# A change to a kernel

A Trainium2 kernel in raw Bass for eight cores. Each change is traced through the code before it is run; then its result is given, and at the end why.

## The inputs

From the reference program:

~~~python
kernel_name = 'mk_flamingo_gated_d2_seqx_r4_c130c2'
~~~

The reference program's inputs, by name, type and shape, before any split over the cores:

~~~text
x: float32 [2, 512, 256]
ctx_1024: float32 [2, 1024, 256]
fside_1x1xSxS2_0: float32 [1, 1, 512, 1024]
mask_BxSxS2_bf1: bool [2, 512, 1024]
g_xattn: float32 [2]
g_ffn: float32 [2]
L0_xattn_wq: float32 [256, 256]
L0_xattn_bq: float32 [256]
L0_xattn_wk: float32 [256, 256]
L0_xattn_bk: float32 [256]
L0_xattn_wv: float32 [256, 256]
L0_xattn_bv: float32 [256]
L0_xattn_wo: float32 [256, 256]
L0_xattn_bo: float32 [256]
L0_ffn_ternary_weight: int32 [256, 256]
L0_ffn_bias: float32 [256]
L0_ffn_act_scale: float32 []
L1_xattn_Wq: float32 [1024, 256]
L1_xattn_Wk: float32 [1024, 256]
L1_xattn_Wv: float32 [1024, 256]
L1_xattn_Wp: float32 [256, 1024]
L1_ffn_gate_w: float32 [1024, 256]
L1_ffn_up_w: float32 [1024, 256]
L1_ffn_down_w: float32 [256, 1024]
L1_ffn_s_in: float32 [1]
L1_ffn_s_in_down: float32 [1]
~~~

## The kernel

This version passes the check below. Parts that the changes do not touch are left out, as marked.

~~~python
from contextlib import ExitStack
import concourse.bass as bass
from concourse import mybir
ALU = mybir.AluOpType
ACT = mybir.ActivationFunctionType
AX = mybir.AxisListType
F32 = mybir.dt.float32
F32R = mybir.dt.float32r
BF16 = mybir.dt.bfloat16
FP8 = mybir.dt.float8e4
U8 = mybir.dt.uint8
U32 = mybir.dt.uint32
I32 = mybir.dt.int32
RMAX = bass.bass_isa.ReduceOp.max
P = 128
CORES = 8
B, SQ, SK, D = 2, 512, 1024, 256
QTILES = SQ // P
DC = D // P
KC = SK // P
HEADS = 16
DIM0, DIM1 = 16, 64
PAIRS = HEADS // 2
FF = 1024
BLK = 16
# ... lines 26 to 39 left out
SUB = 512
# ... lines 41 to 47 left out
L0 = Layer("l0", 4, 32, (range(0, 2), range(2, 4), range(4, 6), range(6, 8)))
L1 = Layer("l1", 2, 64, (range(0, 4), range(4, 8)))
FILL = [[] for _ in range(HEADS)]
TURNS = 6
GU_TURNS = 4
FILL[0].append(("V", 0, 3))
for _tp in range(4):
    FILL[2 + _tp].append(("V", 1, _tp))
    FILL[6 + _tp].append(("V", 2, _tp))
    FILL[10 + _tp].append(("V", 3, _tp))
for _p in range(3, PAIRS):
    for _half in range(2):
        FILL[2 * (_p - 3) + _half + 1].append(("K", _p, _half))
IN_PS_O = {("V", 0, 1), ("V", 0, 3), ("K", 3, 0)}
BESIDE_KEYS = {unit for units in FILL for unit in units if unit[0] == "V" and len(units) > 1}
# ... lines 63 to 76 stand in the diff
LATE = [[unit for unit in units if unit[0] == "K"] for units in FILL]
for _t in (1,):
    MIDST[_t], LATE[_t] = LATE[_t], MIDST[_t]
# ... lines 80 to 87 stand in the diff
    loads = dict(x=x, ctxT=ctxT, mask=mask, fside=fside, cols=cols, wq0=wq0, wk0=wk0, wv0=wv0, wo0=wo0,
                 w_tern=w_tern, wq1=wq1, wk1=wk1, wv1=wv1, wp1=wp1, ident=ident)
    with ExitStack() as st:
        T = {}
        def sb(name, shape, dt=F32, stack=st):
            T[name] = stack.enter_context(nc.sbuf_tensor("t_" + name, shape, dt))
            return T[name]
        sb("ident", [P, P])
        ident_bf = sb("ident_bf", [P, P], BF16)
        x_sb = sb("x", [P, D])
        xn = sb("xn", [P, D])
        xnT = sb("xnT", [P, DC, P])
        sb("rows", [P, sum(n for _, n in ROWS)])
        sb("cols", [P, sum(n for _, n in COLS)])
        part_of = {}
        for tile, parts in (("rows", ROWS), ("cols", COLS)):
# ... lines 104 to 107 left out
        s_both = T["rows"][:, 5:7]
        tg, s_act, s_in_, s_down, bo_sb, bf_sb = (part_of[n] for n, _ in ROWS)
        bk_sb, bq_sb, side_sb, bv_sb = (part_of[n] for n, _ in COLS)
# ... lines 111 to 130 left out
        with ExitStack() as here:
            ctx = sb("ctxT", [P, DC, SK], stack=here)
        ctx_lo = sb("ctx_lo", [P, DC, SK], F32R)
        probs = sb("probs", [P, NB, SK])
        with ExitStack() as here:
            wk1_sb = sb("wk1", [P, DC, HEADS * DIM1], stack=here)
            wv1_sb = sb("wv1", [P, DC, HEADS * DIM1], stack=here)
# ... lines 138 to 144 left out
        fside_sb = sb("fside", [P, SK])
        with ExitStack() as here:
# ... lines 147 to 150 left out
            wq0_sb = sb("wq0", [P, DC, D], stack=here)
            with ExitStack() as inner:
                wk0_sb = sb("wk0", [P, DC, D], stack=inner)
# ... lines 154 to 162 left out
        with ExitStack() as here:
            wq1_sb = sb("wq1", [P, DC, HEADS * DIM1], stack=here)
        pt1 = sb("pt1", [P, 2, L1.side, KC, P])
        with ExitStack() as here:
            pt0 = sb("pt0", [P, 2, L0.side, KC, P], stack=here)
            k0 = sb("k0", [P, PAIRS, SK // 2], F32R, here)
# ... lines 169 to 173 left out
            with ExitStack() as inner:
                wv0_sb = sb("wv0", [P, DC, D], stack=inner)
            wv0_lo = sb("wv0_lo", [P, DC, D], F32R, here)
            wo0_sb = sb("wo0", [P, L0.groups, D], stack=here)
            mask_u8 = sb("mask", [P, SK], U8, here)
# ... lines 179 to 202 left out
        ps_s = st.enter_context(nc.psum_tensor("ps_s", [P, 2, SK], F32))
        ps_t = st.enter_context(nc.psum_tensor("ps_t", [P, 2, 512], F32))
        ps_o = st.enter_context(nc.psum_tensor("ps_o", [P, 512], F32))
        ps_j = st.enter_context(nc.psum_tensor("ps_j", [P, 512], F32))
        def sem(name):
            return st.enter_context(nc.semaphore(name))
        G = {n: sem("s_" + n) for n in (
            "warm", "clock", "q0tokens", "q0four", "wk0part", "wv0hi", "wv0lo", "maskbias", "zeroed", "identbf", "tanh", "var", "sd", "xn", "xnT", "dve",
            "k0", "k0hi", "k0lo", "q0", "q0raw", "q0hi", "q0scaled", "q0lo", "v0act", "v0dve",
            "y0", "res0", "turn_rec", "xint", "turn_int", "xintT", "ff0", "turn_x",
            "k1", "k1hi", "k1lo", "parthi", "parthi1", "ctxlo", "part", "q1", "q1hi", "q1lo", "j", "v1out",
# ... lines 214 to 220 stand in the diff
            for L in (L0, L1)}
        block = st.enter_context(nc.Block())
        def blocks(v):
            return v.rearrange("p (b e) -> p b e", e=BLK)
        def spread(v, n):
            return v.unsqueeze(2).to_broadcast([P, n // BLK, BLK])
        def part_tiles(i):
            name, c, half = PARTS[i]
            cols = slice(half * 512, (half + 1) * 512)
            return [v[:, c, cols] for v in {"ctx": (ctx, ctx_hi, ctx_lo), "wk1": (wk1_sb, wk1_hi, wk1_lo),
                                            "wv1": (wv1_sb, wv1_hi, wv1_lo)}[name]]
        def keys_bank0(c, half):
            return ps_s[:, 0, half * 512:(half + 1) * 512] if c == 0 else (ps_o, ps_j)[half][:, :]
# ... lines 234 to 244 left out
        def turn_bank(L, t, half):
            if L is L1 or t < OWN_BANKS:
                return ps_t[:, half, :], (t - 1, half)
            i = 2 * (t - OWN_BANKS) + half
            bank = (ps_t[:, 0, :], ps_t[:, 1, :], ps_j[:, :])[i % 3]
            if i >= 3:
                return bank, (OWN_BANKS + (i - 3) // 2, (i - 3) % 2)
            return bank, (OWN_BANKS - 1, i) if i < 2 else None
# ... lines 253 to 264 left out
        banks = {"j": ps_j[:, :], "o": ps_o[:, :], "t": ps_t[:, 0, :], "s0": ps_s[:, 1, 0:512], "s1": ps_s[:, 1, 512:1024]}
        def early_bank(p, half):
            return ps_s[:, p, half * 512:(half + 1) * 512] if p < 2 else (ps_j, ps_o)[half][:, :]
        def bank_of(L, unit):
            if unit[0] == "W":
                return ("j", "s0", "s1", "o", "o", "j")[unit[1]]
            if L is L0:
                return "jo"[unit[2] % 2]
            if unit in BESIDE_KEYS:
                return "t"
            return "o" if unit in IN_PS_O else "j"
        @block.sync
# ... lines 277 to 289 stand in the diff
                        for part, (src, made) in enumerate(((k0_hi, "k0hi"), (k0_lo, "k0lo"))):
                            sp.wait_ge(G[made], 2 * c + half + 1)
                            at = 2 * w * half + w * part
                            sp.dma_start(k0[at:at + w, p, :].bitcast(F32),
# ... lines 294 to 303 stand in the diff
                sp.dma_start(w_raw[:, m, :], w_ff[:, m, :]).then_inc(LD[name], 16)
            sp.wait_ge(G["k1hi"], 2 * PAIRS)
            load("wp1")
            sp.wait_ge(G["final"], 1)
            sp.dma_start(out, x_sb[:, :]).then_inc(G["out"], 16)
            sp.wait_ge(G["out"], 16)
        @block.gpsimd
        def _(pool):
            pool.memset(clock[:, :], 1.0).then_inc(G["clock"], 1)
            pool.memset(warm[:, :], 1.0).then_inc(G["warm"], 1)
            pool.memset(v0[:, :, :, :], 0.0).then_inc(G["zeroed"], 1)
            pool.wait_ge(LD["ident"], 16)
            pool.tensor_scalar(ident_bf[:, :], T["ident"][:, :], 1.0, 0.0, ALU.mult, ALU.add
# ... lines 317 to 351 stand in the diff
            pool.wait_ge(G["part"], 2)
            for h in range(2):
                pool.wait_ge(G["q0hi"], 3 + h)
                if h:
                    pool.wait_ge(G["q0lo"], 3)
                hi, lo = (q[:, h, 4:8, :].rearrange("p n q -> p (n q)") for q in (q0_hi, q0_lo))
                pool.tensor_scalar(scaled, q0_raw[:, 512:1024], side_sb[:, h:h + 1], 0.0, ALU.mult, ALU.add
                                   ).then_inc(G["q0scaled"], 1)
                pool.wait_ge(G["q0scaled"], h + 1)
                pool.tensor_tensor(lo, scaled, hi.bitcast(F32), ALU.subtract).then_inc(G["q0lo"], 1)
            pool.wait_ge(G["q0lo"], 4)
            def spread_reciprocals(L, g):
# ... lines 364 to 367 left out
                elif L is L1:
# ... lines 369 to 373 left out
            for g in range(L0.groups):
                for i in SPLIT[g]:
                    split(i)
                spread_reciprocals(L0, g)
            for i in SPLIT[L0.groups]:
                split(i)
# ... lines 380 to 406 left out
        def _(pe):
            def second_keys0(half):
                keys, bank, name = slice(half * 512, (half + 1) * 512), keys_bank0(1, half), "oj"[half]
                free(name)
                former[name] = G["k0lo"], 3 + half
                terms = [(w[:, c, :], k[:, c, keys]) for w, k in (
                    (wk0_hi, ctx_hi), (wk0_lo[:, :, P:D], ctx_hi), (wk0_hi, ctx_lo)) for c in range(DC)]
                pe.wait_ge(G["parthi1" if half else "parthi"], 2)
                for n, (w, k) in enumerate(terms):
                    if n == 2 * DC:
                        context_split(half)
                    mm = pe.matmul(bank, w, k, start=(n == 0), stop=(n == len(terms) - 1))
                mm.then_inc(G["k0"], 1)
            def context_split(half):
                pe.wait_ge(*((G["part"], 2) if half else (G["ctxlo"], 2)))
            def project_values0(tp):
# ... lines 423 to 425 left out
                for i in range(2):
                    keys = slice((2 * tp + i) * P, (2 * tp + i + 1) * P)
                    terms = [(k[:, c, keys], w[:, c, :]) for c in range(DC)
                             for k, w in ((ctx_hi, wv0_hi), (ctx_hi, wv0_lo), (ctx_lo, wv0_hi))]
                    for n, (k, w) in enumerate(terms):
                        mm = pe.matmul(bank[:, i * D:(i + 1) * D], k, w, start=(n == 0),
                                       stop=(n == len(terms) - 1))
                return mm
            def project_keys1(p, half, bank, cols=slice(0, 512)):
                pe.wait_ge(G["part"], 4 if p < PAIRS // 2 else 8)
                keys = slice(half * 512 + cols.start, half * 512 + cols.stop)
                terms = [(w[:, c, p * P:(p + 1) * P], k[:, c, keys]) for c in range(DC)
                         for w, k in ((wk1_hi, ctx_hi), (wk1_hi, ctx_lo), (wk1_lo, ctx_hi))]
                for n, (w, k) in enumerate(terms):
                    mm = pe.matmul(bank[:, cols], w, k, start=(n == 0), stop=(n == len(terms) - 1))
                return mm
            def project_values1(quad, tp, bank, tiles=range(2)):
                pe.wait_ge(G["part"], 6 if quad < 2 else 10)
                cols = slice(quad * D, (quad + 1) * D)
                for i in tiles:
                    keys = slice((2 * tp + i) * P, (2 * tp + i + 1) * P)
                    terms = [(k[:, c, keys], w[:, c, cols]) for c in range(DC)
                             for k, w in ((ctx_hi, wv1_hi), (ctx_hi, wv1_lo), (ctx_lo, wv1_hi))]
                    for n, (k, w) in enumerate(terms):
                        mm = pe.matmul(bank[:, i * D:(i + 1) * D], k, w, start=(n == 0),
                                       stop=(n == len(terms) - 1))
                return mm
            def turn(bank, pieces, eye):
                for i, piece in enumerate(pieces):
                    mm = pe.transpose(bank[:, i * P:(i + 1) * P], piece, eye)
                return mm
# ... lines 457 to 462 left out
            def fill(L, unit):
                kind, n, part = unit
                name = bank_of(L, unit)
                bank = banks[name]
                free(name)
                if L is L0:
                    mm = project_values0(part)
                    former[name] = (G["v0act"], part + 1) if part < 3 else (G["v0dve"], part - 2)
                elif kind == "K":
                    mm = project_keys1(n, part, bank)
                    former[name] = G["k1lo"], 2 * n + part + 1
                elif kind == "W":
                    mm = turned_weights(n, bank)
                    former[name] = G["wturned"], n + 1
                else:
                    mm = project_values1(n, part, bank)
                    former[name] = G["v1out"], 4 * n + part + 1
                mm.then_inc(G["j"], 1)
            def scores0(t):
# ... lines 482 to 488 left out
                for part, q in enumerate((q0_hi, q0_lo)):
                    for half in range(2):
                        rows = slice(half * P // 2, (half + 1) * P // 2)
                        mm = pe.matmul(ps_s[:, t % 2, half * 512:(half + 1) * 512], q[rows, h, p, :], k0[rows, p, :],
                                       start=(part == 0), stop=(part == 1))
                mm.then_inc(s["scores"], 1)
            def scores1(p):
# ... lines 496 to 501 left out
                for half in range(2):
                    cols = slice(half * 512, (half + 1) * 512)
                    for i, (q, k) in enumerate(terms):
                        for h in range(2):
                            rows = slice(h * DIM1, (h + 1) * DIM1)
                            mm = pe.matmul(ps_s[:, h, cols], q[rows, p, :], k[rows, slot, cols], start=(i == 0),
                                           stop=(i == len(terms) - 1))
                mm.then_inc(s["scores"], 1)
            def turn_probs(L, t):
                s = S[L.name]
                pe.wait_ge(s["exp"], t + 1)
                for half in range(2):
# ... lines 514 to 516 left out
                    elif t == 0:
                        pe.wait_ge(G["q1lo"], half + 1)
                    elif before:
# ... lines 520 to 526 left out
            def weigh_values(L, g, chunks):
# ... lines 528 to 530 left out
                if chunks and chunks[0] == 0:
# ... lines 532 to 534 left out
                    elif g and not own:
                        pe.wait_ge(s["attn"], g)
                    elif L is L1:
# ... lines 538 to 546 left out
                for c in chunks or ():
                    for j in range(L.side):
# ... lines 549 to 553 left out
                        mm = pe.matmul(weighed[j * w:(j + 1) * w, :], values, pt[:, g % 2, j, c, :],
                                       start=(c == 0), stop=(c == KC - 1), skip_group_check=True)
                if chunks and chunks[-1] == KC - 1:
                    if not own:
                        pe.wait_ge(s["spread"], g + 1)
                        mm = pe.transpose(divisors, rec_wide[:, g % 2, :], T["ident"][:, :])
                    mm.then_inc(s["pv"], 1)
            def attention0(meanwhile):
                for t in range(3):
                    scores0(t)
                    meanwhile(t)
                for t in range(HEADS):
# ... lines 566 to 573 stand in the diff
            def attention1(meanwhile):
                scores1(0)
                meanwhile()
                for t in range(HEADS):
                    if t % 2 == 0 and t // 2 + 1 < PAIRS:
                        scores1(t // 2 + 1)
                    turn_probs(L1, t)
                    if t < L1.side:
                        for unit in FILL[t]:
                            fill(L1, unit)
                    else:
                        weigh_values(L1, t // L1.side - 1, L1.chunks[t % L1.side])
                        for unit in MIDST[t] + LATE[t]:
                            if bank_of(L1, unit) == "t":
# ... lines 588 to 600 stand in the diff
                turn(ps_t[:, half, :], columns(of), T["ident"][:, :]).then_inc(G["q0"], 1)
            def raise_clock(n, bank=ps_t[:, 1, 0:P]):
                for _ in range(n):
                    pe.matmul(bank, clock[:, :], clock[:, :], start=True, stop=True)
            pe.wait_ge(G["clock"], 1)
            raise_clock(CLOCK[0])
# ... lines 607 to 635 stand in the diff
                project_out0(g)
            project_out0(L0.groups - 1).then_inc(G["y0"], 1)
            def early_keys(p, halves=range(2), parts=range(2)):
                for half in halves:
                    if len(parts) == 2:
                        mm = project_keys1(p, half, early_bank(p, half))
                    else:
                        at, = parts
                        mm = project_keys1(p, half, early_bank(p, half), slice(256 * at, 256 * at + 256))
                    if parts[-1] == 1:
                        mm.then_inc(G["k1"], 1)
            def early_values(tp, tiles):
                name = bank_of(L1, ("V", 0, tp))
# ... lines 649 to 651 left out
                mm = project_values1(0, tp, banks[name], tiles)
                if tiles[-1] == 1:
                    mm.then_inc(G["j"], 1)
# ... lines 655 to 666 left out
            for c in range(DC):
                mm = pe.matmul(ps_t[:, 1, 0:D], x_intT[:, c, :], tern[:, c, :], start=(c == 0), stop=(c == DC - 1))
            mm.then_inc(G["ff0"], 1)
# ... lines 670 to 676 left out
            pe.wait_ge(LD["wq1"], 16)
            pe.wait_ge(G["xnT"], 2)
            for n in range(2):
                for i in range(4):
                    for c in range(DC):
                        at = (4 * n + i) * P
                        mm = pe.matmul(ps_t[:, n, i * P:(i + 1) * P], wq1_sb[:, c, at:at + P], xnT[:, c, :],
                                       start=(c == 0), stop=(c == DC - 1))
                mm.then_inc(G["q1"], 1)
# ... lines 686 to 701 left out
            def project_out(g):
                pe.wait_ge(S["l1"]["attn"], g + 1)
                return pe.matmul(ps_s[:, 0, 0:D], attn[:, g, :], wp1_sb[:, g, :], start=(g == 0),
# ... lines 705 to 707 left out
            pe.wait_ge(LD["wp1"], 16)
# ... lines 709 to 712 left out
            for i in range(GU_TURNS):
                fill(L1, ("W", i, 0))
            pe.wait_ge(G["centred"], 1)
            raise_clock(CLOCK[1])
# ... lines 717 to 720 left out
            for half in range(2):
                for j in range(2):
                    for c in range(DC):
                        mm = pe.matmul(ps_s[:, j, half * 512:(half + 1) * 512], xqT[:, c, :],
                                       guT[:, j, c, half * 512:(half + 1) * 512], start=(c == 0),
                                       stop=(c == DC - 1))
                    mm.then_inc(G["gu"], 1)
            for i in range(GU_TURNS, TURNS):
                fill(L1, ("W", i, 0))
            all_copied(pe, L1, HEADS - 1)
            pe.wait_ge(G["hid"], 2)
            raise_clock(CLOCK[2])
            pe.wait_ge(G["hscale"], 1)
            raise_clock(CLOCK[3])
            pe.wait_ge(G["wturned"], TURNS)
            raise_clock(TCLOCK[0])
            for half in range(2):
                cols = slice(DOWN_AT[half], DOWN_AT[half + 1])
                pe.wait_ge(G["hq%d" % half], 1)
                turn(ps_t[:, half, :].bitcast(BF16), columns(hq[:, cols]), ident_bf[:, :]).then_inc(G["turn_h"], 1)
                raise_clock(TCLOCK[1], ps_s[:, 0, 0:P])
                pe.wait_ge(G["hT%d" % half], 1)
                for c in range(cols.start // P, cols.stop // P):
                    mm = pe.matmul(ps_o[:, 0:D], hT[:, c, :], dnT[:, c, :], start=(c == 0), stop=(c == FF // P - 1))
            mm.then_inc(G["down"], 1)
        @block.scalar
        def _(act):
# ... lines 748 to 757 left out
            def copy_turned(L, t):
# ... lines 759 to 761 left out
                for half in range(2):
                    if copier(L, t, half) == "dve":
                        continue
                    chunks = slice(half * KC // 2, (half + 1) * KC // 2)
# ... lines 766 to 772 left out
            def high_keys0(c, half):
                act.wait_ge(G["k0"], 2 * c + half + 1)
                keys = slice(half * 512, (half + 1) * 512)
                act.activation(k0_hi[:, c, keys], keys_bank0(c, half), ACT.Identity, bias=bk_sb[:, c:c + 1]
                               ).then_inc(G["k0hi"], 1)
            def high_queries0(half):
                act.wait_ge(G["q0raw"], half + 1)
                for h in range(2):
                    act.activation(q0_hi[:, h, 4 * half:4 * half + 4, :].rearrange("p n q -> p (n q)"),
                                   q0_raw[:, half * 512:(half + 1) * 512], ACT.Copy, scale=side_sb[:, h:h + 1]
                                   ).then_inc(G["q0hi"], 1)
            def take_values0(tp):
                act.wait_ge(G["j"], tp + 1)
                if tp == 0:
                    act.wait_ge(G["zeroed"], 1)
                act.activation(v0[:, 2 * tp:2 * tp + 2, :, 0:DIM0].rearrange("p c h d -> p (c h) d"),
# ... lines 789 to 795 stand in the diff
                pairs = ps_j[:, half * P:(half + 1) * P].rearrange("p (n d) -> p n d", n=4)
                act.activation(q0_four[:, 4 * half:4 * half + 4, :, :],
                               pairs.unsqueeze(2).to_broadcast([P, 4, 4, 2 * DIM0]), ACT.Copy).then_inc(G["q0four"], 1)
            act.wait_ge(G["warm"], 1)
            load_table(ACT.Sqrt)
            act.dma_start(T["ident"][:, :], ident).then_inc(LD["ident"], 16)
            act.dma_start(T["cols"][:, :], loads["cols"]).then_inc(LD["cols"], 16)
            deviation()
            load_table(ACT.Exp)
# ... lines 805 to 831 stand in the diff
            load_table(ACT.Sqrt)
            def high_keys1(p, half, bank):
                if p >= K1_SLOTS:
                    act.wait_ge(S["l1"]["scores"], p - K1_SLOTS + 1)
                act.activation(k1_half(k1_hi, p, half), bank, ACT.Copy).then_inc(G["k1hi"], 1)
            def take_early(p, halves=range(2)):
                for half in halves:
                    act.wait_ge(G["k1"], 2 * p + half + 1)
                    high_keys1(p, half, early_bank(p, half))
            taken = [SK // (2 * P)]
            def take(unit):
                kind, n, part = unit
                bank = banks[bank_of(L1, unit)]
                taken[0] += 1
                act.wait_ge(G["j"], taken[0])
                if kind == "K":
                    high_keys1(n, part, bank)
                elif kind == "W":
# ... lines 850 to 854 left out
                else:
                    if n >= 2:
                        act.wait_ge(S["l1"]["pv"], 2 * (n - 2) + 2)
                    act.activation(v1[:, n % 2, 2 * part:2 * part + 2, :].rearrange("p c n -> p (c n)"),
# ... lines 859 to 863 left out
            take(("V", 0, 0))
# ... lines 865 to 867 left out
            take(("V", 0, 1))
# ... lines 869 to 890 left out
            take(("V", 0, 2))
            for t in range(HEADS):
                for unit in LATE[t - 1] if t else []:
                    take(unit)
# ... lines 895 to 899 left out
                for unit in MIDST[t]:
                    take(unit)
# ... lines 902 to 909 left out
            for half in range(2):
                cols = slice(half * 512, (half + 1) * 512)
                act.wait_ge(G["gu"], 2 * half + 1)
                act.activation(sig[:, cols], ps_s[:, 0, cols], ACT.Silu, scale=gsc[:, 3, 0:1]).then_inc(G["silu"], 1)
            for i in range(GU_TURNS, TURNS):
                take(("W", i, 0))
            for half in range(2):
                cols = slice(DOWN_AT[half], DOWN_AT[half + 1])
                act.wait_ge(G["clamped"], half + 1)
                act.activation(power[:, cols], over[:, cols], ACT.Square, scale=SQUARE ** 0.5).then_inc(G["square"], 1)
# ... lines 920 to 924 left out
        def _(dve):
# ... lines 926 to 934 left out
            def done(n):
                dve.wait_ge(G["dve"], n)
            lns = [0]
            def layernorm(centred=None):
# ... lines 939 to 953 left out
                dve.tensor_scalar(xn[:, :], x_sb[:, :], mv[:, 0:1], rs, ALU.subtract, ALU.mult
                                  ).then_inc(G["xn"], 1)
            def maxima(L, t):
# ... lines 957 to 960 left out
                dve.tensor_tensor_reduce(out=probs[:, t % NB, :], in0=ps_s[:, t % 2, :],
# ... lines 962 to 985 left out
                    dve.wait_ge(s["pv"], g + 1)
                then(dve.tensor_copy(attn[:, g, :], divisors))
                if L is L0 and g == L0.groups - 1:
                    meanwhile0()
                    dve.wait_ge(s["pv"], g + 1)
                ins = dve.tensor_tensor(attn[:, g, :], weighed, attn[:, g, :], ALU.mult)
                if L is L0:
                    then(ins)
                    ins = dve.tensor_scalar(attn[:, g, :], attn[:, g, :], bv_sb[:, g:g + 1], None, ALU.add)
                ins.then_inc(s["attn"], 1)
# ... lines 996 to 1003 stand in the diff
                    if t + 3 < HEADS:
                        maxima(L0, t + 3)
                    copy_turned0(t)
                    reciprocals0(t)
                    between0(t)
                take_weighed(L0, L0.groups - 2)
                take_weighed(L0, L0.groups - 1)
            def attention1():
                for t in range(2):
                    maxima(L1, t)
# ... lines 1014 to 1026 left out
            def raw_queries0(half):
                dve.wait_ge(G["q0"], half + 1)
                pairs = slice(4 * half, 4 * half + 4)
                dve.tensor_tensor(q0_raw[:, half * 512:(half + 1) * 512].rearrange("p (n q) -> p n q", q=P),
                                  ps_t[:, half, :].rearrange("p (n q) -> p n q", q=P),
                                  bq_sb[:, pairs].unsqueeze(2).to_broadcast([P, 4, P]), ALU.add
                                  ).then_inc(G["q0raw"], 1)
            def low_queries0(h):
                dve.wait_ge(G["q0hi"], h + 1)
                hi, lo = (q[:, h, 0:4, :].rearrange("p n q -> p (n q)") for q in (q0_hi, q0_lo))
                dve.scalar_tensor_tensor(out=lo, in0=q0_raw[:, 0:512], scalar=side_sb[:, h:h + 1],
                                         in1=hi.bitcast(F32), op0=ALU.mult, op1=ALU.subtract
                                         ).then_inc(G["q0lo"], 1)
            def take_values0(tp):
                dve.wait_ge(G["j"], tp + 1)
                dve.tensor_copy(v0[:, 2 * tp:2 * tp + 2, :, 0:DIM0].rearrange("p c h d -> p (c h) d"),
                                values_bank0(tp).rearrange("p (n d) -> p n d", d=DIM0)).then_inc(G["v0dve"], 1)
            def low_keys0(c, half):
                dve.wait_ge(G["k0hi"], 2 * c + half + 1)
                keys = slice(half * 512, (half + 1) * 512)
                dve.scalar_tensor_tensor(out=k0_lo[:, c, keys], in0=keys_bank0(c, half), scalar=bk_sb[:, c:c + 1],
                                         in1=k0_hi[:, c, keys].bitcast(F32), op0=ALU.add, op1=ALU.subtract
                                         ).then_inc(G["k0lo"], 1)
            def low_keys1(p, half, bank):
                dve.wait_ge(G["k1hi"], 2 * p + half + 1)
                dve.tensor_tensor(k1_half(k1_lo, p, half), bank, k1_half(k1_hi, p, half).bitcast(F32), ALU.subtract
# ... lines 1053 to 1056 left out
            def largest(m, half):
                dve.wait_ge(LD[("gate", "up", "down")[m]], 16)
# ... lines 1059 to 1064 left out
            def residual0():
                for name in ("rows", "w_tern"):
                    dve.wait_ge(LD[name], 16)
# ... lines 1068 to 1071 left out
                                              op0=ALU.mult, op1=ALU.add))
            def scales0():
                then(dve.tensor_scalar(sc[:, 8:9], s_act, 1e-5, None, ALU.max))
                then(dve.reciprocal(sc[:, 9:10], sc[:, 8:9]))
                dve.tensor_scalar(sc[:, 12:13], sc[:, 8:9], 3.0e38, None, ALU.min)
                dve.memset(sc[:, 10:12], 0.0)
                then(dve.tensor_tensor(not_nan[:, :], s_act, s_act, ALU.is_equal))
                dve.copy_predicated(sc[:, 10:11], not_nan[:, :], sc[:, 12:13])
                then(dve.copy_predicated(sc[:, 11:12], not_nan[:, :], sc[:, 9:10]))
            def gates0():
# ... lines 1082 to 1089 stand in the diff
            dve.wait_ge(LD["x"], 16)
            layernorm()
            dve.wait_ge(LD["wk0"], 16)
            dve.tensor_copy(wk0_hi[:, :, :], wk0_sb[:, :, P:D]).then_inc(G["wk0part"], 1)
            dve.wait_ge(G["wk0part"], 1)
# ... lines 1095 to 1111 stand in the diff
            attention0()
            largest(0, 1)
            dve.wait_ge(G["y0"], 1)
            dve.scalar_tensor_tensor(out=x_sb[:, :], in0=ps_j[:, 0:D], scalar=tg[:, 0:1], in1=x_sb[:, :],
                                     op0=ALU.mult, op1=ALU.add).then_inc(G["res0"], 1)
            dve.wait_ge(G["res0"], 1)
            layernorm()
            dve.wait_ge(G["xn"], 2)
            then(dve.tensor_scalar(rnd[:, :], xn[:, :], sc[:, 11:12], QB, ALU.mult, ALU.min))
            then(dve.tensor_scalar(rnd[:, :], rnd[:, :], -QB, ROUND, ALU.max, ALU.add))
            dve.tensor_scalar(x_int[:, :], rnd[:, :], -ROUND, None, ALU.add).then_inc(G["xint"], 1)
# ... lines 1123 to 1129 left out
            def low_queries1(n):
                dve.wait_ge(G["q1hi"], n + 1)
                dve.scalar_tensor_tensor(out=q1_four(q1_lo, n), in0=ps_t[:, n, :], scalar=D ** -0.5,
                                         in1=q1_four(q1_hi, n).bitcast(F32), op0=ALU.mult, op1=ALU.subtract
                                         ).then_inc(G["q1lo"], 1)
            scale_parts = [wblk[:, k, :, :].rearrange("p m b -> p (m b)") for k in range(4)]
            def weight_scales(step):
                _, r1, scale, _ = scale_parts
                low8, least8, high8 = [wblk8[:, k, :] for k in range(3)]
                if step == 1:
                    e4m3_scale(r1, high8, least8)
                    e4m3_low(r1, low8)
                    for m in range(NMAT):
                        of = slice(m * NBLK, (m + 1) * NBLK)
# ... lines 1144 to 1179 left out
            def off_grid(a, square, out):
                return dve.scalar_tensor_tensor(out=out, in0=square, scalar=GRID, in1=a, op0=ALU.add, op1=ALU.subtract)
# ... lines 1182 to 1186 left out
            def weights_to_grid(i):
                m, j = divmod(i, MCOLS // SUB)
                cols = slice(j * SUB, (j + 1) * SUB)
                w, q = w_raw[:, m, cols], w_fp4[:, m, cols]
# ... lines 1191 to 1213 left out
            dve.wait_ge(LD["fside"], 16)
            attention1()
            dve.wait_ge(G["y1"], 1)
            then(dve.scalar_tensor_tensor(out=x_sb[:, :], in0=ps_s[:, 0, 0:D], scalar=tg[:, 1:2], in1=x_sb[:, :],
                                          op0=ALU.mult, op1=ALU.add))
            r0 = blk[:, 0, 0:D // BLK]
            def centre():
                then(dve.tensor_scalar(xn[:, :], x_sb[:, :], mv[:, 0:1], None, ALU.subtract))
# ... lines 1222 to 1227 left out
            def inverse_scales(n, sixth, unscaled):
                r0, r1, _, _, least, inverse = (blk[:, k, 0:n // BLK] for k in range(6))
                _, least8, high8 = (blk8[:, k, 0:n // BLK] for k in range(3))
# ... lines 1231 to 1235 left out
            def block_scales(n):
                _, r1, scale = (blk[:, k, 0:n // BLK] for k in range(3))
                low8, _, high8 = (blk8[:, k, 0:n // BLK] for k in range(3))
# ... lines 1239 to 1247 left out
            done(over_scaled)
# ... lines 1249 to 1251 left out
            halves = slice(0, 512), slice(512, FF)
            def half_blocks(k, half):
                return blk[:, k, half * 512 // BLK:(half + 1) * 512 // BLK]
            for half, cols in enumerate(halves):
                dve.wait_ge(G["gu"], 2 * half + 2)
                dve.wait_ge(G["silu"], half + 1)
                dve.scalar_tensor_tensor(out=hid[:, cols], in0=ps_s[:, 1, cols], scalar=gsc[:, 3, 1:2],
                                         in1=sig[:, cols], op0=ALU.mult, op1=ALU.mult).then_inc(G["hid"], 1)
                dve.wait_ge(G["hid"], half + 1)
                largest_hid = mark(dve.tensor_reduce(half_blocks(0, half), blocks(hid[:, cols]), AX.X, ALU.max,
                                                     apply_absolute_value=True))
            done(largest_hid)
            inverse_scales(FF, sc[:, 4:5], sc[:, 6:7])
            dve.sem_inc(G["hscale"], 1)
            for half in range(2):
                cols = slice(DOWN_AT[half], DOWN_AT[half + 1])
                then(dve.tensor_tensor(blocks(over[:, cols]), blocks(hid[:, cols]),
                                       spread(blk[:, 5, cols.start // BLK:cols.stop // BLK], cols.stop - cols.start),
                                       ALU.mult))
                clamp(over[:, cols]).then_inc(G["clamped"], 1)
            block_scales(FF)
            for half in range(2):
                cols = slice(DOWN_AT[half], DOWN_AT[half + 1])
                dve.wait_ge(G["square"], half + 1)
                then(add_grid(over[:, cols], power[:, cols]))
                then(off_grid(over[:, cols], power[:, cols], grid[:, cols]))
                dve.tensor_tensor(blocks(hq[:, cols]), blocks(grid[:, cols]),
                                  spread(blk[:, 2, cols.start // BLK:cols.stop // BLK], cols.stop - cols.start),
# ... lines 1280 to 1284 left out
            dve.wait_ge(G["down"], 1)
            dve.scalar_tensor_tensor(out=x_sb[:, :], in0=ps_o[:, 0:D], scalar=sc[:, 13:14], in1=x_sb[:, :],
                                     op0=ALU.mult, op1=ALU.add).then_inc(G["final"], 1)
def kernel(**inputs):
# ... lines 1289 to 1308 left out
    shared = {
        "rows": np.concatenate([one_row[n] for n, _ in ROWS]),
        "cols": np.concatenate([by_column[n] for n, _ in COLS], 1),
        "wq0": turned(v["L0_xattn_wq"]), "wk0": turned(v["L0_xattn_wk"]), "wv0": turned(v["L0_xattn_wv"]),
        "wo0": by_partition(wo.reshape(HEADS * L0.width, D)),
        "w_tern": turned(v["L0_ffn_ternary_weight"]),
        "wq1": turned(v["L1_xattn_Wq"]), "wk1": turned(v["L1_xattn_Wk"]), "wv1": turned(v["L1_xattn_Wv"]),
        "wp1": turned(v["L1_xattn_Wp"]),
        "w_ff": np.stack([by_partition(v["L1_ffn_" + n + "_w"]).reshape(P, MCOLS) for n in ("gate", "up", "down")], 1),
        "ident": np.eye(P, dtype=np.float32),
    }
    mask = v["mask_BxSxS2_bf1"].view(np.uint8)
    maps = []
    for core in range(CORES):
        b, tile = divmod(core, QTILES)
        rows = slice(tile * P, (tile + 1) * P)
        own_inputs = {"x": v["x"][b, rows], "ctxT": turned(v["ctx_1024"][b]), "mask": mask[b, rows],
                      "fside": v["fside_1x1xSxS2_0"][0, 0, rows]}
# ... lines 1327 to 1334 left out
~~~

## The check

Each version is built for the chip and then run in the instruction-level simulator with its race detector on. The run must end, and the outputs must be finite and agree with the reference within bounds. A version can fail by a data race, a semaphore race, a deadlock, NaN or inf, wrong values, a read of memory that it has not written, or a refusal by the build. The simulator fills memory that was never written with NaN and refuses most reads of bytes that still belong to an earlier tile. The race detector takes semaphore waits and drains, with what follows from them, as order. Queue order serves between TensorE's matmuls and transposes, except in the row-tile case below; on another engine it does not order a compute instruction's write after an earlier compute instruction's read, whatever the distance. It also counts as data races, when nothing orders them, two engines on one PSUM bank and 32-partition quadrant, reads included; two matmuls from different row tiles of one tiling mode into one bank and quadrant; and two Pool instructions in which different Q7 cores both read or both write the same 16 partitions, the cores being counted from each operand's start partition. A wait on an engine's compute instruction covers its earlier compute instructions. Most reads of SBUF or PSUM bytes last written under another tensor's name are refused, padding included.

## Change 1, to the kernel above

~~~diff
--- before.py
+++ after.py
@@ -63,14 +63,13 @@
 PARTS = [("ctx", c, half) for half in range(2) for c in range(DC)]
 for _half in range(2):
     PARTS += [(m, c, _half) for m in ("wk1", "wv1") for c in range(DC)]
-SPLIT = (range(0), range(4, 6), range(6, 8), range(0), range(8, 12))
+SPLIT = (range(4, 6), range(6, 8), range(8, 10), range(10, 12), range(0))
 QUANT = [[] for _ in range(HEADS)]
 for _i in range(NSUB):
     QUANT[2 + _i].append(_i)
 STEPS = [() for _ in range(HEADS)]
 STEPS[2:6] = (0,), (1, 2), (3,), (4,)
 STEPS[11] = (5,)
-FILL0 = [[("V", 0, 2)], [("V", 0, 3)]] + [[] for _ in range(HEADS - 2)]
 BETWEEN0 = (13, 14, 15)
 TANH0 = 6
 MIDST = [[unit for unit in units if unit[0] == "V"] for units in FILL]
@@ -80,8 +79,9 @@
 ROWS = [("gates", 4), ("act_scale", 1), ("s_in", 1), ("s_in_down", 1), ("bo0", D), ("b_ffn", D)]
 COLS = [("bk0", DC), ("bq0", PAIRS), ("side0", 2), ("bv0", L0.groups)]
 ACT_COPIES = 3
-OWN_BANKS = 3
-CLOCK = (40, 72, 30, 60, 55)
+OWN_BANKS = 2
+CLOCK = (40, 72, 30, 60)
+FRONT_CLOCK = (8, 14, 14)
 TCLOCK = (16, 8)
 DOWN_AT = (0, 640, FF)
 def build(nc, x, ctxT, mask, fside, rows, cols, wq0, wk0, wv0, wo0, w_tern, wq1, wk1, wv1, wp1, w_ff, ident, out):
@@ -214,7 +214,7 @@
             "wblkmax", "gmax", "wscale", "wover", "wsquare", "wgrid", "wfp4",
             "y1", "wturned", "centred", "xq", "turn_xq", "xqT", "gu", "silu", "hid", "hscale", "clamped", "square", "hq0", "hq1", "turn_h", "hT0", "hT1", "down",
             "final", "out")}
-        LD = {n: sem("ld_" + n) for n in [*loads, "rows", "gate", "up", "down"]}
+        LD = {n: sem("ld_" + n) for n in [*loads, "rows", "ctxT0", "ctxT1", "gate", "up", "down"]}
         K0S = [sem("k0_pair%d" % p) for p in range(PAIRS)]
         S = {L.name: {n: sem(f"{L.name}_{n}") for n in (
             "scores", "max", "exp", "rec", "norm", "spread", "turn0", "turn1", "copyact", "copydve", "pv", "attn")}
@@ -277,13 +277,18 @@
         def _(sp):
             def load(name):
                 sp.dma_start(T[name][tuple([slice(None)] * len(T[name].shape))], loads[name]).then_inc(LD[name], 16)
-            for name in ("x", "wk0", "ctxT", "wq0", "wv0", "mask"):
+            for name in ("x", "wq0", "wk0"):
+                load(name)
+            for c in range(DC):
+                sp.dma_start(ctx[:, c, :], ctxT[:, c, :]).then_inc(LD["ctxT%d" % c], 16)
+            for name in ("wv0", "mask"):
                 load(name)
             w = 2 * DIM0
             for c in range(DC):
                 if c:
                     sp.dma_start(T["rows"][:, :], rows.partition_broadcast(P)).then_inc(LD["rows"], 16)
                     load("w_tern")
+                    load("wk1")
                 for i in range(P // w):
                     p = c * (P // w) + i
                     for half in range(2):
@@ -294,10 +299,10 @@
                                          src[i * w:(i + 1) * w, c, half * 512:(half + 1) * 512].bitcast(F32)
                                          ).then_inc(K0S[p], 16)
             load("wo0")
-            load("wk1")
+            load("wv1")
             for p in range(PAIRS):
                 sp.wait_ge(K0S[p], 64)
-            for name in ("wq1", "wv1", "fside"):
+            for name in ("wq1", "fside"):
                 load(name)
             sp.wait_ge(S["l0"]["scores"], HEADS)
             for m, name in enumerate(("gate", "up", "down")):
@@ -317,35 +322,38 @@
                                ).then_inc(G["identbf"], 1)
             def split(i):
                 raw, hi, lo = part_tiles(i)
-                if i < 4:
-                    pool.wait_ge(G["k0"], PARTS[i][2] + 1)
-                elif i == 4:
+                if i == 4:
                     pool.wait_ge(G["j"], KC // 2)
+                    pool.wait_ge(G["k0"], 2 * DC)
                     pool.wait_ge(G["q0lo"], 4)
                     pool.wait_ge(LD["wk1"], 16)
                 if i == 6:
                     pool.wait_ge(LD["wv1"], 16)
                 if i >= 4:
                     pool.tensor_scalar(hi, raw, 1.0, 0.0, ALU.mult, ALU.add).then_inc(G["parthi"], 1)
-                if i < 4:
-                    pool.wait_ge(G["parthi1"], i - 1)
-                else:
-                    pool.wait_ge(G["parthi"], i - 1)
+                pool.wait_ge(G["parthi"], i - 1)
                 pool.tensor_tensor(lo, raw, hi.bitcast(F32), ALU.subtract).then_inc(G["part"], 1)
-            pool.wait_ge(LD["ctxT"], 16)
+            def low_context(i, done):
+                raw, hi, lo = part_tiles(i)
+                _, c, half = PARTS[i]
+                pool.wait_ge(G["k0"], half + 1)
+                pool.wait_ge(*((G["parthi1"], c + 1) if half else (G["parthi"], c + 1)))
+                pool.tensor_tensor(lo, raw, hi.bitcast(F32), ALU.subtract).then_inc(G[done], 1)
             for i in (2, 3):
                 raw, hi, _ = part_tiles(i)
+                pool.wait_ge(LD["ctxT%d" % PARTS[i][1]], 16)
                 pool.tensor_scalar(hi, raw, 1.0, 0.0, ALU.mult, ALU.add).then_inc(G["parthi1"], 1)
+            low_context(1, "ctxlo")
             pool.wait_ge(LD["wv0"], 16)
             pool.tensor_scalar(wv0_hi[:, :, :], wv0_sb[:, :, :], 1.0, 0.0, ALU.mult, ALU.add).then_inc(G["wv0hi"], 1)
             pool.wait_ge(G["wv0hi"], 1)
             pool.tensor_tensor(wv0_lo[:, :, :], wv0_sb[:, :, :], wv0_hi[:, :, :].bitcast(F32), ALU.subtract
                                ).then_inc(G["wv0lo"], 1)
-            split(2)
+            low_context(2, "part")
             pool.wait_ge(LD["mask"], 16)
             pool.tensor_scalar(mask_bias[:, :], mask_u8[:, :], -MASKED, MASKED, ALU.mult, ALU.add
                                ).then_inc(G["maskbias"], 1)
-            split(3)
+            low_context(3, "part")
             scaled = q0_raw[:, 0:512]
             pool.wait_ge(LD["cols"], 16)
             pool.wait_ge(G["q0lo"], 2)
@@ -566,8 +574,8 @@
                     if t + 3 < HEADS:
                         scores0(t + 3)
                     turn_probs(L0, t)
-                    for unit in FILL0[t]:
-                        fill(L0, unit)
+                    if t == 0:
+                        second_keys0(1)
                     if t >= L0.side:
                         weigh_values(L0, t // L0.side - 1, L0.chunks[t % L0.side])
                 weigh_values(L0, L0.groups - 1, range(KC))
@@ -588,13 +596,15 @@
                                 former["t"] = copied(L1, t, 0)
                             fill(L1, unit)
                 weigh_values(L1, L1.groups - 1, range(KC))
-            def first_keys0(half):
-                keys = slice(half * 512, (half + 1) * 512)
-                pe.wait_ge(LD["ctxT"], 16)
+            def first_keys0():
                 for c in range(DC):
-                    mm = pe.matmul(ps_s[:, 0, keys], wk0_sb[:, c, 0:P], ctx[:, c, keys], start=(c == 0),
-                                   stop=(c == DC - 1))
-                mm.then_inc(G["k0"], 1)
+                    pe.wait_ge(LD["ctxT%d" % c], 16)
+                    for half in range(2):
+                        keys = slice(half * 512, (half + 1) * 512)
+                        mm = pe.matmul(ps_s[:, 0, keys], wk0_sb[:, c, 0:P], ctx[:, c, keys], start=(c == 0),
+                                       stop=(c == DC - 1))
+                        if c == DC - 1:
+                            mm.then_inc(G["k0"], 1)
             def turn_queries0(half):
                 pe.wait_ge(G["q0four"], half + 1)
                 of = q0_four[:, 4 * half:4 * half + 4, :, :].rearrange("p n r d -> p (n r d)")
@@ -607,29 +617,29 @@
             pe.wait_ge(LD["ident"], 16)
             pe.wait_ge(G["xn"], 1)
             turn(ps_o, columns(xn), T["ident"][:, :]).then_inc(G["turn_x"], 1)
-            raise_clock(CLOCK[4])
-            pe.wait_ge(LD["wk0"], 16)
-            first_keys0(0)
+            raise_clock(FRONT_CLOCK[0], ps_s[:, 1, 0:P])
             pe.wait_ge(LD["wq0"], 16)
             pe.wait_ge(G["xnT"], 1)
             for c in range(DC):
                 mm = pe.matmul(ps_j[:, 0:D], xnT[:, c, :], wq0_sb[:, c, :], start=(c == 0), stop=(c == DC - 1))
             mm.then_inc(G["q0tokens"], 1)
-            first_keys0(1)
+            raise_clock(FRONT_CLOCK[1], ps_s[:, 1, 0:P])
             for half in range(2):
                 turn_queries0(half)
+            raise_clock(FRONT_CLOCK[2], ps_s[:, 1, 0:P])
+            pe.wait_ge(LD["wk0"], 16)
+            first_keys0()
             pe.wait_ge(G["wk0part"], 2)
             second_keys0(0)
             fill(L0, ("V", 0, 0))
+            fill(L0, ("V", 0, 1))
             def project_out0(g):
                 pe.wait_ge(S["l0"]["attn"], g + 1)
                 return pe.matmul(ps_j[:, 0:D], attn[:, g, :], wo0_sb[:, g, :], start=(g == 0),
                                  stop=(g == L0.groups - 1))
             def meanwhile0(t):
-                if t == 0:
-                    second_keys0(1)
-                if t == 1:
-                    fill(L0, ("V", 0, 1))
+                if t < 2:
+                    fill(L0, ("V", 0, t + 2))
             attention0(meanwhile0)
             pe.wait_ge(LD["wo0"], 16)
             for g in range(L0.groups - 1):
@@ -789,7 +799,7 @@
                                values_bank0(tp).rearrange("p (n d) -> p n d", d=DIM0), ACT.Copy).then_inc(G["v0act"], 1)
             def high_part(i):
                 raw, hi, _ = part_tiles(i)
-                act.wait_ge(LD["ctxT"], 16)
+                act.wait_ge(LD["ctxT%d" % PARTS[i][1]], 16)
                 act.activation(hi, raw, ACT.Copy).then_inc(G["parthi"], 1)
             def copy_queries0(half):
                 act.wait_ge(G["q0tokens"], 1)
@@ -805,27 +815,27 @@
             act.wait_ge(G["turn_x"], 1)
             act.activation(xnT[:, :, :].rearrange("p c q -> p (c q)"), ps_o[:, 0:D], ACT.Copy
                            ).then_inc(G["xnT"], 1)
-            for i in range(2):
-                high_part(i)
-            act.wait_ge(LD["cols"], 16)
-            high_keys0(0, 0)
             copy_queries0(0)
             copy_queries0(1)
-            high_keys0(0, 1)
+            act.wait_ge(LD["cols"], 16)
+            high_part(0)
             high_queries0(0)
+            high_part(1)
+            for half in range(2):
+                high_keys0(0, half)
             high_keys0(1, 0)
             take_values0(0)
             high_queries0(1)
+            take_values0(1)
             exponentials(L0, 0)
-            high_keys0(1, 1)
-            take_values0(1)
+            take_values0(2)
             exponentials(L0, 1)
             for t in range(HEADS):
                 if t + 2 < HEADS:
                     exponentials(L0, t + 2)
                 copy_turned(L0, t)
                 if t == 0:
-                    take_values0(2)
+                    high_keys0(1, 1)
                 if t == TANH0:
                     act.wait_ge(LD["rows"], 16)
                     act.activation(tg[:, :], tg[:, :], ACT.Tanh).then_inc(G["tanh"], 1)
@@ -996,8 +1006,6 @@
             def attention0():
                 for t in range(3):
                     maxima(L0, t)
-                    if t < 2:
-                        low_keys0(1, t)
                 for t in range(HEADS):
                     if t % L0.side == 0 and t >= 2 * L0.side:
                         take_weighed(L0, t // L0.side - 2)
@@ -1082,8 +1090,10 @@
                 then(dve.tensor_scalar(sc[:, 10:11], sc[:, 10:11], tg[:, 2:3], None, ALU.mult))
                 then(dve.tensor_scalar(bf_sb[:, :], bf_sb[:, :], tg[:, 2:3], None, ALU.mult))
             def between0(t):
+                if t == 0:
+                    take_values0(3)
                 if t == 1:
-                    take_values0(3)
+                    low_keys0(1, 1)
                 if t in BETWEEN0:
                     (residual0, scales0, gates0)[BETWEEN0.index(t)]()
             dve.memset(eps[:, :], EPS)
@@ -1095,17 +1105,17 @@
             dve.tensor_tensor(wk0_lo[:, :, P:D], wk0_sb[:, :, P:D], wk0_hi[:, :, :].bitcast(F32), ALU.subtract
                               ).then_inc(G["wk0part"], 1)
             dve.wait_ge(LD["cols"], 16)
+            for half in range(2):
+                raw_queries0(half)
+            for h in range(2):
+                low_queries0(h)
+            raw, hi, lo = part_tiles(0)
             dve.wait_ge(G["k0"], 1)
-            for i in range(DC):
-                raw, hi, lo = part_tiles(i)
-                dve.wait_ge(G["parthi"], i + 1)
-                dve.tensor_tensor(lo, raw, hi.bitcast(F32), ALU.subtract).then_inc(G["ctxlo"], 1)
-            low_keys0(0, 0)
-            raw_queries0(0)
-            low_keys0(0, 1)
-            low_queries0(0)
-            low_queries0(1)
-            raw_queries0(1)
+            dve.wait_ge(G["parthi"], 1)
+            dve.tensor_tensor(lo, raw, hi.bitcast(F32), ALU.subtract).then_inc(G["ctxlo"], 1)
+            for half in range(2):
+                low_keys0(0, half)
+            low_keys0(1, 0)
             dve.wait_ge(G["maskbias"], 1)
             def meanwhile0():
                 largest(0, 0)
~~~

### Trace

1. The hunks in order.
 - `SPLIT`, `FILL0`: Pool part order; PE value units 2 and 3 leave the turn loop.
 - `OWN_BANKS` 3→2, `CLOCK` loses its fifth entry, `FRONT_CLOCK` added: turn banks, warm-up matmuls.
 - `LD`: `ctxT0`, `ctxT1`.
 - SP: wq0 earlier, ctxT in two DMAs, wk1 and wv1 earlier.
 - Pool: `split` reduced to i≥4, `low_context`, semaphores ctxlo, part, parthi1, k0.
 - PE loop: `second_keys0(1)` at t=0 in ps_j.
 - PE front: `first_keys0` with c outer and later; clock matmuls in ps_s[:,1]; V1, V2 and V3 earlier.
 - ACT: front reordered, `high_keys0(1,1)` inside the loop.
 - DVE: front reordered, `low_keys0(1,1)` in `between0(1)`, V3 in `between0(0)`.

2. Part counters. Does `pool.wait_ge(G["parthi"], i - 1)` still count? ACT's `high_part(0)` and `high_part(1)` give 2. `split(4)` increments to 3 and waits 3; `split(7)` reaches 6 and waits 6; `split(11)` reaches 10 and waits 10. `part` is 2 after `low_context(2)` and `low_context(3)`, then 4, 6, 8 and 10 after splits 5, 7, 9 and 11. `project_keys1` wants 4 or 8, `project_values1` wants 6 or 10, and PARTS[4:8] are wk1 c0, wk1 c1, wv1 c0, wv1 c1 of half 0. The counts agree. Pool's first `parthi` comes after it waited for 2 in `low_context(1)`, so DVE's wait for 1 can only be met by `high_part(0)` first.

3. `ctxlo` now has two writers, DVE (part 0) and Pool (part 1). Can another increment meet the wait? There are two increments in all and `context_split(0)` waits for 2, so both are needed. It closes.

4. Context overwritten in place. `ctx` leaves its stack before `ctx_lo` of the same size is taken, so a low part may land on raw context. PE now reads (c0,h0), (c0,h1), (c1,h0) with k0=1, (c1,h1) with k0=2. Part 0 (DVE) waits k0≥1 and parthi≥1; part 1 (Pool) waits k0≥1 and parthi≥2; parts 2 and 3 wait `half + 1` = 2 and parthi1≥1 or 2. Raw readers of each quarter are one matmul and one high copy, both covered. Half 1 is still being read at k0=1, but parts 0 and 1 are half 0 only. The Trainium skill (TensorE page) says matmuls complete in program order, so an increment on the c=1 matmul covers the c=0 one.

5. Split DMA. The matmul and high-copy readers of `ctx[:, c, :]` each wait for their own c: `first_keys0` inside the c loop, `high_part(i)` and Pool's high parts through `PARTS[i][1]`. Each semaphore gets 16 from one DMA. No printed line still waits on `LD["ctxT"]`.

6. Interleaved accumulation in `first_keys0`. Halves 0:512 and 512:1024 of ps_s[:,0] are 2 KiB each, so two banks. The skill (PSUM page) gives the zero region of a first matmul as one bank; neither half clears the other's bits.

7. Clock matmuls go to ps_s[:,1,0:P]. Is anyone reading that bank? The first later use is `scores0(1)`, on PE itself, with `start=(part == 0)`. Front banks ps_o, ps_j, ps_t and ps_s[:,0] hold the live data. It closes. Printed uses of `CLOCK` are 0 to 3.

8. Query front. `q0tokens` goes to ps_j, and ACT's two copies give q0four=2. `turn_queries0(0)` and `(1)` go to the ps_t banks, q0=2. DVE adds the bias to both halves, q0raw=2. ACT `high_queries0(0)` waits q0raw≥1 and gives q0hi=2; DVE `low_queries0` then gives q0lo=2. ACT waits `cols` before `side_sb` and `bk_sb`. Pool overwrites `q0_raw[:, 0:512]` only after q0lo≥2 and q0hi≥3. It closes.

9. Banks o and j, by trip.
 - `second_keys0(0)` in o: PE already waited xnT, so ACT's read of ps_o is done; former o = k0lo 3.
 - V0 in j: q0four≥2 was waited; former j = v0act 1.
 - V1 in o: waits k0lo 3, which DVE's `low_keys0(1,0)` makes before the maxima; former o = v0act 2.
 - V2 in j: waits v0act 1; former j = v0act 3. V3 in o: waits v0act 2; former o = v0dve 1.
 - `second_keys0(1)` in j at t=0: waits v0act 3; former j = k0lo 4.
 ACT makes v0act 1 and 2 before `exponentials(L0, 0)` and 3 before `exponentials(L0, 1)`. Each wait is met by work that precedes its own need.

10. Is half 1 of the context ready for V2? V2 now runs before `second_keys0(1)`, whose waits used to precede it. The opening lines of `project_values0` are left out. `context_split` stands as a separate function immediately before it, which fits a call there, but the line is unseen. Part 2 and parthi1 2 come from Pool without any PE score, so such a wait cannot stall.

11. Deadlock around the late key half. PE t=0: scores0(3), turn_probs(0), second_keys0(1), k0=4. ACT t=0: exp 2, copy of turn 0, then `high_keys0(1,1)`, k0hi=4. DVE trip 0: maxima 3, copy, V3 (j≥4, issued in `meanwhile0(1)`). DVE trip 1: maxima 4 (scores0(4), PE trip 1), copy of turn 1, `low_keys0(1,1)`, k0lo=4. SP then moves pairs 4 to 7. With 16 keys columns per head padded to 32 rows, pairs 0 to 3 come from c=0, so heads 0 to 7 need only k0lo 2; head 8 is scored at PE trip 5. No cycle appears.

12. `OWN_BANKS = 2`. t=0 and 1 use ps_t. t=2: i=0,1, predecessors (1,0) and (1,1). t=3: i=2 is ps_j with None, i=3 is ps_t[:,0] with predecessor (2,0). t=15: i=26 is ps_j with predecessor (13,1), i=27 is ps_t[:,0]. The None case must wait for the last reader of ps_j, now `low_keys0(1,1)`. Its lines in `turn_probs` are left out; `former["j"]` holds k0lo 4, so a call of `free("j")` would close it, and a wait fixed at v0act 3 would not. If it is k0lo 4, DVE trip 1 supplies it before PE trip 3. `project_out0` reuses ps_j after the last `weigh_values`, which consumes the copies of turn 15.

13. Earlier splits. `split(4)` overwrites shared scratch, as its waits suggest: j≥4, q0lo≥4 and the new `pool.wait_ge(G["k0"], 2 * DC)`. The new one is needed because `second_keys0(1)` now follows V3; k0≥4 covers it. wk1 is issued after k0lo≥2 and needs nothing from Pool beyond its opening `clock` and `warm` memsets. wv1 now loads before the `K0S` waits, while wq1 still follows them. `wv1_sb` is taken before the wq0 block, so no printed line makes wv1 share with k0_hi or k0_lo; the intervening allocations are left out.

14. V3's copy by DVE follows Pool's zeroing of v0: j≥4 follows PE's v0act≥2, which follows ACT's `zeroed` wait. It closes.

15. Weighing. Every printed chain closes, including the fresh k0≥4 wait that tracks the moved matmuls. The riskiest new access is the ps_j turn at t=3 after `second_keys0(1)`; the printed `former[name] = G["k0lo"], 3 + half` records the right reader, though the consuming line is unseen. The next is V2 reading half 1. The forecast is a pass, with the remaining risk in those left-out lines.

Verdict before the run: it passes the check (chance of passing: 75 in 100).

### Result

The version passed the check.

## Why change 1 passed

A near version failed with a data race:

~~~text
RaceCondition: Single-core race (core 0)
WRITE(t_wk1_hi) without proper synchronization with prior op READ(t_wk0_hi) which is PE instruction #175, but this WRITE is only synchronized with PE instructions through #154.
Prior Instruction I-516 :  PE Matmult wait:S[s_part]>=2 out=[dt.float32@ps_j_set:[[512, 128], [1, 512]]] in=[dt.float32r@t_ctx_lo_set+512:[[2048, 128], [1, 512]], dt.float32r@t_wk0_hi_set:[[256, 128], [1, 128]]] start_tensor_calc=False stop_tensor_calc=False tile_size=(128, 128) tile_position=(0, 0) 
[cut]
~~~

From that version to this one:

~~~diff
--- before.py
+++ after.py
@@ -325,4 +325,5 @@
                 if i == 4:
                     pool.wait_ge(G["j"], KC // 2)
+                    pool.wait_ge(G["k0"], 2 * DC)
                     pool.wait_ge(G["q0lo"], 4)
                     pool.wait_ge(LD["wk1"], 16)
~~~

The place that the near version breaks is Pool's `split(5)`, behind the waits of `split(4)`: it writes `wk1_hi` while PE may still need `wk0_hi`. In the passing kernel before the change, `meanwhile0(0)` issued `second_keys0(1)` ahead of V1, V2 and V3, so `pool.wait_ge(G["j"], KC // 2)`, that is j≥4, was met only by V3 and covered the key matmuls as earlier PE instructions. Change 1 moves V2 and V3 into `meanwhile0` and `second_keys0(1)` into turn 0, after V3. Now j≥4 says nothing about those matmuls. The added `pool.wait_ge(G["k0"], 2 * DC)` does: `first_keys0` gives k0=2, `second_keys0(0)` 3, `second_keys0(1)` 4.

The near version lacks only that line. Its message has WRITE(t_wk1_hi) against READ(t_wk0_hi), PE instruction #175, with the write ordered only through #154. The prior matmul writes `ps_j`, waits `S[s_part]>=2` and reads `t_ctx_lo_set+512`: the first low-context term (c=0) of `second_keys0(1)`.

The deciding rule is the check's: a wait on an engine's compute instruction covers its earlier compute instructions, not later ones. The message shows that the two tensors share bytes; those allocations are not printed.

On a chip. No chip run of this version is shown, and a pass in the simulator leaves that open.

The trace in hindsight. The forecast was right. Step 13 decided it: "The new one is needed because `second_keys0(1)` now follows V3; k0≥4 covers it", which the near version's message confirms. Step 11 has one false clause: the keys of a head are not padded to 32 rows. `w = 2 * DIM0` makes the 32 rows the two 16-row heads of one pair, so its conclusion that pairs 0 to 3 come from c=0 still stands. Step 13's shared scratch was inferred from the waits; the message proves the sharing for `wk1_hi` and `wk0_hi`. Steps 10 and 12 rested on left-out lines (the opening of `project_values0`, the None case in `turn_probs`), and step 13 on unseen allocations for wv1 and wq1. The pass settles these for the simulator's check. Step 15 ranked the ps_j turn at t=3 as the riskiest access; the near version broke at `split(5)` instead.

To carry over. When a matmul group is moved behind the instruction whose count another engine waits for, check every overwrite that relied on that count to cover the group, including tensors that share bytes, and find a wait that covers the moved group, such as one on its own increment.
